# A change to a kernel

A Trainium2 kernel in raw Bass. Each change is traced through the code before it is run; then its result is given, and at the end why.

## The inputs

From the reference program:

~~~python
kernel_name = 'mk_xattn_ffn_d2_seqx_r8_f9e1e2'
~~~

The reference program's inputs, by name, type and shape:

~~~text
x: float32 [8, 128, 256]
ctx_2048: float32 [8, 128, 256]
L0_xattn_theta_w: float32 [64, 128]
L0_xattn_theta_b: float32 [64]
L0_xattn_phi_w: float32 [64, 128]
L0_xattn_phi_b: float32 [64]
L0_xattn_g_w: float32 [64, 128]
L0_xattn_g_b: float32 [64]
L0_xattn_ln_gamma: float32 [64, 256]
L0_xattn_ln_beta: float32 [64, 256]
L0_xattn_out_w: float32 [128, 64]
L0_xattn_out_b: float32 [128]
L0_ffn_w_gate: float32 [1024, 256]
L0_ffn_w_up: float32 [1024, 256]
L0_ffn_w_down: float32 [256, 1024]
L1_xattn_Wq: float32 [256, 256]
L1_xattn_bq: float32 [256]
L1_xattn_Wkv: float32 [256, 512]
L1_xattn_bkv: float32 [512]
L1_xattn_Wp: float32 [256, 256]
L1_xattn_bp: float32 [256]
L1_ffn_w1: float32 [1024, 256]
L1_ffn_b1: float32 [1024]
L1_ffn_gamma: float32 [1024]
L1_ffn_beta: float32 [1024]
L1_ffn_w2: float32 [256, 1024]
L1_ffn_b2: float32 [256]
~~~

## The kernel

This version passes the check below. Parts that the changes do not touch are left out, as marked.

~~~python
from contextlib import ExitStack
import numpy as np
import concourse.bass as bass
from concourse import mybir
ALU = mybir.AluOpType
ACT = mybir.ActivationFunctionType
AX = mybir.AxisListType
F32 = mybir.dt.float32
BF16 = mybir.dt.bfloat16
I16 = mybir.dt.int16
P = 128
T = 8
NP = T // 2
D = 256
F = 1024
FC = F // P
L = 64
H = 16
HD = D // H
NK = T * P
SLOT = 64
EPS = 1e-5
QMIN = 1e-8
LN255 = float(np.log(255.0))
# ... lines 25 to 32 stand in the diff
def by_dve(u):
    return u % MOVE_EVERY == 0
def moved_by_dve(u):
    return u // MOVE_EVERY + 1
def build(nc, x, ctx_in, att_w, out_w, gam_bet, cols, ident, hada, blk, rows, wide_rows, w_gate, w_up, w_down,
          wq, wkv, wp, w1, w2, out):
    with ExitStack() as stack:
        def sb(name, shape, dt=F32):
            return stack.enter_context(nc.sbuf_tensor(name, shape, dt))
        def sem(name):
            return stack.enter_context(nc.semaphore(name))
        xs = sb("xs", [P, T, D])
        cx = sb("cx", [P, T, D])
        xc = sb("xc", [P, T, D])
        x1 = sb("x1", [P, T, D])
        xn = sb("xn", [P, T, D])
        x2, x3 = xc, xs
        attw = sb("attw", [P, 3 * L])
        outw = sb("outw", [P, P])
        gb = sb("gb", [P, 2, D])
        col = sb("col", [P, 6])
        idf = sb("idf", [P, P])
        idb = sb("idb", [P, P], BF16)
        h256 = sb("h256", [P, 3, P])
        half_mean = sb("half_mean", [P, P])
        ones = sb("ones", [P, P])
        mhalf = sb("mhalf", [P, T])
# ... lines 60 to 63 left out
        wps = sb("wps", [P, 2, D])
# ... lines 65 to 71 left out
        mv = sb("mv", [P, 4, T, 2])
        ve = sb("ve", [P, 4, T])
        rstd = sb("rstd", [P, 4, T])
        small = sb("small", [P, 24, T])
        am, amr, sd, fac, ymx, ycl, yrc, yqs, ydq, nmr = (small[:, i, :] for i in range(10))
        ra = sb("ra", [P, 9 * 1024])
        thph = ra[:, 0:2048].rearrange("p (j n) -> p j n", j=NP)
        gsb = ra[:, 2048:2560].rearrange("p (b n) -> p b n", b=2)
        prob = ra[:, 2560:4608].rearrange("p (b n) -> p b n", b=2)
        probT = ra[:, 4608:6656].rearrange("p (b n) -> p b n", b=2)
        tx = ra[:, 6656:7168].rearrange("p (b n) -> p b n", b=2)
        hh = ra[:, 7168:7680].rearrange("p (b n) -> p b n", b=2)
        hh2 = ra[:, 7680:8192].rearrange("p (b n) -> p b n", b=2)
        kT = ra[:, 0:4096].bitcast(BF16).rearrange("p (j n) -> p j n", j=H // 2)
        qT = ra[:, 4096:8192].bitcast(BF16).rearrange("p (t j n) -> p t j n", t=T, j=H // 2)
        vq = ra[:, 8192:9216].bitcast(BF16).rearrange("p (t n) -> p t n", t=T)
        rb = sb("rb", [P, 12 * 1024])
        ctxT = rb[:, 0:2048].rearrange("p (c n) -> p c n", c=2)
        vT = rb[:, 2048:4096].rearrange("p (c n) -> p c n", c=2)
        vi = rb[:, 4096:5120].bitcast(I16).rearrange("p (c n) -> p c n", c=2)
        vb = rb[:, 5120:6144].bitcast(BF16).rearrange("p (c n) -> p c n", c=2)
        kb = rb[:, 6144:6656]
        ki = rb[:, 6656:6912].bitcast(I16)
        kh = rb[:, 7168:7680]
        kr1 = rb[:, 7680:8192]
        k3 = [rb[:, 8192 + 1024 * b:9216 + 1024 * b].bitcast(BF16) for b in range(2)]
        inter = rb[:, 0:8192].rearrange("p (v c n) -> p v c n", v=2, c=FC)
# ... lines 99 to 109 stand in the diff
        rowv.update({n: wide[:, F * i:F * i + F] for i, n in enumerate(WIDE_ROWS)})
        hC = [rb[:, 8192 + 1024 * b:9216 + 1024 * b] for b in range(2)]
        xqi = sb("xqi", [P, 2, 2 * D], I16)
        xqb = sb("xqb", [P, 2, 2 * D], BF16)
        xqT = sb("xqT", [P, 2, NK], BF16)
        sB = sb("sB", [P, NK])
        diag = sb("diag", [P, 2, P])
        gs = sb("gs", [P, 2, 512])
        sl = sb("sl", [P, 2, 512])
        yi = sB[:, :].bitcast(I16).rearrange("p (b n) -> p b n", b=2)
        yb = gs[:, :, :].rearrange("p b n -> p (b n)").bitcast(BF16).rearrange("p (b n) -> p b n", b=2)
        yT = sl[:, :, :].rearrange("p b n -> p (b n)").bitcast(BF16).rearrange("p (b n) -> p b n", b=2)
        nmax = sb("nmax", [P, 2, 4])
        psm = sb("psm", [P, 2, 4])
        prc = sb("prc", [P, 2, 4])
        mvt = sb("mvt", [P, 2, 2])
        mst = sb("mst", [P, 2, 4])
        ka = sb("ka", [P, 2 * H])
        ks = sb("ks", [P, 2 * H])
        kr = sb("kr", [P, 2 * H])
        sq = sb("sq", [P, T, H])
        va = sb("va", [P, 3, 2])
        nm = sb("nm", [P, 2])
        eb = sb("eb", [P, 2])
        es = sb("es", [P, 2, H])
        er = sb("er", [P, H])
        ps = stack.enter_context(nc.psum_tensor("ps", [P, 8 * 512], F32))
        def bank(b, n=1):
            return ps[:, b * 512:(b + n) * 512]
        def bank16(b):
            return bank(b).bitcast(BF16)
        ld_x = [sem(f"ld_x{j}") for j in range(NP)]
        ld_c = [sem(f"ld_c{j}") for j in range(NP)]
        ld_att, ld_const, ld_row, ld_kvw, ld_qpw = (sem(n) for n in
                                                    ("ld_att", "ld_const", "ld_row", "ld_kvw", "ld_qpw"))
        ld_wide = sem("ld_wide")
        ld_w = [sem(f"ld_w{i}") for i in range(5)]
        out_done = sem("out_done")
        const_set = sem("const_set")
        idb_set = sem("idb_set")
        xc_set = sem("xc_set")
        dve_link = sem("dve_link")
        pool_link = sem("pool_link")
        ln_stats, ln_rstd, ln_out = sem("ln_stats"), sem("ln_rstd"), sem("ln_out")
        w_abs, w_tot, w_scale, w_int, w_tern = (sem(n) for n in ("w_abs", "w_tot", "w_scale", "w_int", "w_tern"))
        a_thph, a_g, a_thph_sb, a_g_sb = sem("a_thph"), sem("a_g"), sem("a_thph_sb"), sem("a_g_sb")
        a_sc, a_max, a_exp, a_norm, a_pT, a_pT_act, a_pT_dve = (
            sem(n) for n in ("a_sc", "a_max", "a_exp", "a_norm", "a_pT", "a_pT_act", "a_pT_dve"))
        a_tx, a_tx_sb, a_mom, a_avg, a_var, a_rstd, a_h, a_w, a_x1 = (
            sem(n) for n in ("a_tx", "a_tx_sb", "a_mom", "a_avg", "a_var", "a_rstd", "a_h", "a_w", "a_x1"))
        c_t, c_t_sb, k_ps, k_hat, k_hi, k_three, k_tr, k_tr_sb = (
            sem(n) for n in ("c_t", "c_t_sb", "k_ps", "k_hat", "k_hi", "k_three", "k_tr", "k_tr_sb"))
        k_zero = sem("k_zero")
# ... lines 163 to 174 left out
        s_ps, s_max, s_bias, s_exp, s_round, s_tr, s_tr_dve, s_tr_act, s_av = (
            sem(n) for n in ("s_ps", "s_max", "s_bias", "s_exp", "s_round", "s_tr", "s_tr_dve", "s_tr_act", "s_av"))
        o_norm, o_tr, o_tr_sb, p_ps, x3_done, x2b = (
            sem(n) for n in ("o_norm", "o_tr", "o_tr_sb", "p_ps", "x3_done", "x2b"))
# ... lines 179 to 192 left out
        def _(sp):
# ... lines 194 to 201 left out
            sp.dma_start(wps[:, :, :], wp).then_inc(ld_qpw, 16)
# ... lines 203 to 208 left out
            for t in range(T):
                sp.wait_ge(q_tr_sb, t + 1)
                if t >= 2:
                    sp.wait_ge(s_ps, H * (t - 1))
                for e in range(2):
                    r = slice(SLOT * e, SLOT * e + SLOT)
                    sp.dma_start(qz[t % 2][r, :, e, :], qT[r, t, :, :]).then_inc(q_pad[t % 2], 16)
# ... lines 216 to 220 left out
        def _(pool):
# ... lines 222 to 226 left out
            def rsqrt(src, tmp, dst, n, done):
                link(nc.gpsimd.tensor_scalar(tmp, src, EPS, 1.0, ALU.add, ALU.mult))
# ... lines 229 to 239 left out
            for j in range(NP):
                pool.wait_ge(ld_x[j], 16)
                pool.wait_ge(ld_c[j], 16)
                nc.gpsimd.tensor_tensor(pair(xc, j), pair(xs, j), pair(cx, j), ALU.add).then_inc(xc_set, 1)
# ... lines 244 to 246 left out
            for b in range(2):
                v = k3[b].rearrange("p (a s d) -> p a s d", s=4, d=HD)
                nc.gpsimd.memset(v[:, :, 3, :], 0.0).then_inc(k_zero, 1)
            for j in range(NP):
                v = k3[j % 2].rearrange("p (a s d) -> p a s d", s=4, d=HD)
                pool.wait_ge(k_hi, j + 1)
                h3 = kh.rearrange("p (a d) -> p a d", d=HD)
                r3 = kr1.rearrange("p (a d) -> p a d", d=HD)
                link(nc.gpsimd.tensor_tensor(r3, h3, v[:, :, 0, :], ALU.subtract))
                link(nc.gpsimd.tensor_copy(v[:, :, 1, :], r3))
                nc.gpsimd.tensor_tensor(v[:, :, 2, :], r3, v[:, :, 1, :], ALU.subtract).then_inc(k_three, 1)
            for j in range(NP):
                ln(1, j)
            for hf in range(2):
                pool.wait_ge(gu_out, FC * (hf + 1))
                if hf == 1:
                    pool.wait_ge(mix_b, 1)
                    pool.wait_ge(mix_b_pool, 1)
                nc.gpsimd.tensor_tensor(mixed[:, 4:8, :], inter[:, hf, 0:4, :], inter[:, hf, 4:8, :],
                                        ALU.subtract).then_inc(mix_a_pool, 1)
                pool.wait_ge(mix_a_pool, hf + 1)
                pool.wait_ge(mix_a, hf + 1)
                iv = inter[:, hf, :, :].rearrange("p (a b c) n -> p a b (c n)", a=2, b=2)
                mx = mixed.rearrange("p (a b c) n -> p a b (c n)", a=2, b=2)
                nc.gpsimd.tensor_tensor(iv[:, :, 1, :], mx[:, :, 0, :], mx[:, :, 1, :],
                                        ALU.subtract).then_inc(mix_b_pool, 1)
            for j in range(NP):
                ln(2, j)
            for j in range(NP):
                pool.wait_ge(x2_done, 2 * j + 2)
                pool.wait_ge(ld_row, 16)
                nc.gpsimd.tensor_tensor(pair(x1, j), pair(x2, j),
                                        rowv["bp"].unsqueeze(1).to_broadcast([P, 2, D]), ALU.add).then_inc(x2b, 1)
            pool.wait_ge(q_ps, NP)
            nc.gpsimd.memset(rb[:, 0:2048], 0.0).then_inc(qz_zero, 1)
            for u in range(T * H):
                t, h = divmod(u, H)
                pool.wait_ge(s_max, u + 1)
                nc.gpsimd.tensor_scalar(eb[:, u % 2:u % 2 + 1], nm[:, u % 2:u % 2 + 1], sq[:, t, h:h + 1],
                                        LN255, ALU.mult, ALU.add).then_inc(s_bias, 1)
            for j in range(NP):
                ln(3, j)
            for j in range(NP):
                pool.wait_ge(x3_done, 2 * j + 2)
                nc.gpsimd.tensor_tensor(pair(x1, j), pair(x3, j),
                                        rowv["b2"].unsqueeze(1).to_broadcast([P, 2, D]), ALU.add).then_inc(x3b, 1)
            for t in range(T):
                pool.wait_ge(f_st, t + 1)
                rsqrt(ydq[:, t:t + 1], ve[:, 0, t:t + 1], yqs[:, t:t + 1], 1, f_rstd)
        @block.scalar
        def _(act):
            A = nc.scalar.activation
            act.dma_start(idf[:, :], ident).then_inc(ld_const, 16)
            act.dma_start(col[:, :], cols).then_inc(ld_const, 16)
            act.dma_start(gb[:, :, :], gam_bet).then_inc(ld_const, 16)
            act.dma_start(outw[:, :], out_w).then_inc(ld_const, 16)
            act.dma_start(half_mean[:, :], blk).then_inc(ld_const, 16)
            act.dma_start(h256[:, :, :], hada).then_inc(ld_const, 16)
            act.wait_ge(ld_const, 96)
            nc.scalar.activation(idb[:, :], idf[:, :], ACT.Copy).then_inc(idb_set, 1)
            def thph_out(j):
                act.wait_ge(a_thph, j + 1)
                b = bank(4 + j % 2)
                A(thph[:, j, 0:D], b[:, 0:D], ACT.Identity, bias=col[:, 0:1])
                A(thph[:, j, D:2 * D], b[:, D:2 * D], ACT.Identity, bias=col[:, 1:2]).then_inc(a_thph_sb, 1)
            def exps(j):
                act.wait_ge(a_max, j + 1)
                if j >= 2:
                    act.wait_ge(a_pT, j - 1)
                for i in range(4):
                    ins = A(prob[:, j % 2, D * i:D * i + D], bank(2 * (j % 2), 2)[:, D * i:D * i + D], ACT.Exp,
                            bias=nmax[:, j % 2, i:i + 1], accum_out=psm[:, j % 2, i:i + 1])
                ins.then_inc(a_exp, 1)
            def pT_out(j):
# ... lines 321 to 323 left out
                A(probT[:, j % 2, 0:512], bank(2 * (j % 2)), ACT.Copy).then_inc(a_pT_act, 1)
            def tx_out(j):
# ... lines 326 to 328 left out
                A(tx[:, j % 2, :], bank(7)[:, D * (j % 2):D * (j % 2) + D], ACT.Identity,
                  bias=col[:, 2:3]).then_inc(a_tx_sb, 1)
            def w_sums(i):
                act.wait_ge(ld_w[i], 16)
                A(tern[:, i, :], wslot(i), ACT.Abs, accum_out=wsum[:, i:i + 1]).then_inc(w_abs, 1)
            def w_round(i):
# ... lines 335 to 337 left out
                A(wint[:, :], wslot(i), ACT.Identity, scale=wrec[:, i:i + 1]).then_inc(w_int, 1)
# ... lines 339 to 354 left out
            def ctxT_out(j):
                act.wait_ge(c_t, j + 1)
                A(ctxT[:, :, D * j:D * j + D], bank(j % 2).rearrange("p (c n) -> p c n", c=2),
                  ACT.Copy).then_inc(c_t_sb, 1)
            def k_high(j):
# ... lines 360 to 363 left out
                v = k3[j % 2].rearrange("p (a s d) -> p a s d", s=4, d=HD)
                A(v[:, :, 0, :], kh.rearrange("p (a d) -> p a d", d=HD), ACT.Copy).then_inc(k_hi, 1)
            def kT_out(t):
# ... lines 367 to 369 left out
                A(kT[:, :, P * t:P * t + P], bank16(4 + t % 2).rearrange("p (j n) -> p j n", j=H // 2),
                  ACT.Copy).then_inc(k_tr_sb, 1)
            def vT_out(c):
                act.wait_ge(v_ps, c + 1)
                A(vT[:, c, :], bank(6, 2), ACT.Identity, bias=col[:, 4 + c:5 + c]).then_inc(v_sb, 1)
# ... lines 375 to 385 left out
            def sB_out(j):
                act.wait_ge(sb_ps, j + 1)
                A(sB[:, D * j:D * j + D], bank(2 + j % 2)[:, 0:D], ACT.Identity,
                  scale=wmean[:, GATE:GATE + 1]).then_inc(sb_done, 1)
            def silu(n):
# ... lines 391 to 393 left out
                A(sl[:, n % 2, :], gs[:, n % 2, :], ACT.Silu).then_inc(g_silu, 1)
            def y_round(t):
                act.wait_ge(y_scale, t + 1)
                if t >= 2:
                    act.wait_ge(y_bf, t - 1)
                A(yi[:, t % 2, :], bank(2 * (t % 2), 2), ACT.Identity, scale=yqs[:, t:t + 1]).then_inc(y_int, 1)
            for j in range(NP):
                sB_out(j)
            for n in range(2 * FC):
                silu(n)
            for t in range(T):
                y_round(t)
                if t in (1, 4):
                    i = 3 if t == 1 else 4
                    w_sums(i)
                    w_round(i)
            def n_out(j):
                act.wait_ge(n_tr, j + 1)
                A(xn3T[:, :, D * j:D * j + D], bank(j % 2).rearrange("p (c n) -> p c n", c=2),
                  ACT.Copy).then_inc(n_tr_sb, 1)
            def qT_out(t):
                act.wait_ge(q_tr, t + 1)
                A(qT[:, t, :, :], bank16(4 + t % 2).rearrange("p (j n) -> p j n", j=H // 2),
                  ACT.Copy).then_inc(q_tr_sb, 1)
            for j in range(NP):
                n_out(j)
                if j >= 1:
                    qT_out(2 * j - 2)
                    qT_out(2 * j - 1)
            qT_out(T - 2)
# ... lines 424 to 433 stand in the diff
                    if u >= 3:
# ... lines 435 to 451 stand in the diff
                    act.wait_ge(f_norm, t - 1)
                A(hB[t % 2], hA[t % 2], ACT.Gelu).then_inc(f_gelu, 1)
            def f_round(t):
                act.wait_ge(f_scale, t + 1)
                if t >= 2:
                    act.wait_ge(f_bf, t - 1)
                A(yi[:, t % 2, :], hC[t % 2], ACT.Identity, scale=yrc[:, t:t + 1]).then_inc(f_int, 1)
            for t in range(T + 1):
                if t < T:
                    gelu(t)
                if t >= 1:
                    f_round(t - 1)
        @block.vector
        def _(dve):
            V = nc.vector
            link_n = [0]
            def link(ins):
                link_n[0] += 1
                ins.then_inc(dve_link, 1)
                dve.wait_ge(dve_link, link_n[0])
            def ln_statistics(stage_i, j, src):
                for t in (2 * j, 2 * j + 1):
                    ins = V.bn_stats(st[:, t, 0, :], src[:, t, :])
                link(ins)
                for t in (2 * j, 2 * j + 1):
                    ins = V.bn_aggr(mv[:, stage_i, t, :], st[:, t, 0, :])
# ... lines 478 to 489 left out
            def a_maximum(j):
                dve.wait_ge(a_sc, j + 1)
                V.tensor_reduce(nmax[:, j % 2, :], bank(2 * (j % 2), 2).rearrange("p (i n) -> p i n", i=4), AX.X,
# ... lines 493 to 505 left out
            def a_moments(j):
# ... lines 507 to 510 left out
                V.scalar_tensor_tensor(out=mvt[:, j % 2, 1:2], in0=m, scalar=m, in1=mvt[:, j % 2, 1:2],
                                       op0=ALU.mult, op1=ALU.add).then_inc(a_mom, 1)
# ... lines 513 to 518 left out
            def a_affine(j):
# ... lines 520 to 524 left out
                link(V.scalar_tensor_tensor(out=hh2[:, j % 2, :], in0=hh[:, j % 2, :], scalar=s[:, 3:4],
                                            in1=gb[:, 1, :], op0=ALU.mult, op1=ALU.add))
# ... lines 527 to 529 left out
            def a_residual(j):
                dve.wait_ge(a_w, j + 1)
                dve.wait_ge(xc_set, j + 1)
                V.scalar_tensor_tensor(out=pair(x1, j), in0=bank(4, 2).rearrange("p (b n) -> p b n", b=2)[:, :, 0:D],
                                       scalar=col[:, 3:4], in1=pair(xc, j), op0=ALU.add,
                                       op1=ALU.add).then_inc(a_x1, 1)
# ... lines 536 to 573 left out
            def quantise_rows(psum, bias, j, factor, scale, out_i):
                b3 = bias.unsqueeze(1).to_broadcast([P, 2, D])
                link(V.tensor_tensor(kb.rearrange("p (b n) -> p b n", b=2), psum, b3, ALU.add))
                kb3 = kb.rearrange("p (a d) -> p a d", d=HD)
                link(V.tensor_reduce(ka[:, :], kb3, AX.X, ALU.max, apply_absolute_value=True))
                link(V.tensor_scalar(scale, ka[:, :], factor / 127.0, QMIN, ALU.mult, ALU.max))
                link(V.reciprocal(kr[:, :], scale))
                if factor != 1.0:
                    link(V.tensor_scalar(kr[:, :], kr[:, :], factor, None, ALU.mult))
                return V.tensor_tensor(out_i.rearrange("p (a d) -> p a d", d=HD), kb3,
                                       kr[:, :].unsqueeze(2).to_broadcast([P, 2 * H, HD]), ALU.mult)
            def k_quant(j):
# ... lines 586 to 591 left out
                V.tensor_tensor(kh.rearrange("p (a d) -> p a d", d=HD), ki.rearrange("p (a d) -> p a d", d=HD),
                                ks[:, :].unsqueeze(2).to_broadcast([P, 2 * H, HD]), ALU.mult).then_inc(k_hat, 1)
            def v_quant(c):
                dve.wait_ge(v_sb, c + 1)
                link(V.tensor_reduce(va[:, 0, c:c + 1], vT[:, c, :], AX.X, ALU.max, apply_absolute_value=True))
                link(V.tensor_scalar(va[:, 1, c:c + 1], va[:, 0, c:c + 1], 1.0 / 127.0, QMIN, ALU.mult, ALU.max))
                link(V.reciprocal(va[:, 2, c:c + 1], va[:, 1, c:c + 1]))
                link(V.tensor_scalar(vi[:, c, :], vT[:, c, :], va[:, 2, c:c + 1], None, ALU.mult))
                V.tensor_scalar(vb[:, c, :], vi[:, c, :], 127.0, -127.0, ALU.min, ALU.max).then_inc(v_q, 1)
            def v_out(c):
                dve.wait_ge(v_tr, c + 1)
                V.tensor_copy(vq[:, :, P * c:P * c + P],
                              bank16(6 + c).rearrange("p (t n) -> p t n", t=T)).then_inc(v_tr_sb, 1)
# ... lines 605 to 620 left out
            def quantise_tokens(j, levels, n):
                dve.wait_ge(ln_out, NP * (1 if levels == 128.0 else 3) + j + 1)
                tj = slice(2 * j, 2 * j + 2)
                link(V.tensor_reduce(am[:, tj], pair(xn, j), AX.X, ALU.max, apply_absolute_value=True))
# ... lines 625 to 637 left out
            def token_scales(j):
# ... lines 639 to 644 left out
                for i in range(2):
                    ins = V.tensor_scalar(diag[:, i, :], idf[:, :], sd[:, 2 * j + i:2 * j + i + 1], None, ALU.mult)
                ins.then_inc(d_diag, 1)
            for j in range(NP):
                dve.wait_ge(a_x1, j + 1)
                ln_statistics(1, j, x1)
            for j in range(NP):
                ln_apply(1, j, x1)
                quantise_tokens(j, 128.0, j)
                token_scales(j)
                if j >= 1:
                    xqT_out(j - 1, j - 1, bank16((j - 1) % 2)[:, 0:512])
            xqT_out(NP - 1, NP - 1, bank16((NP - 1) % 2)[:, 0:512])
            def g_scale(n):
                hf, c = divmod(n, FC)
                dve.wait_ge(gu_ps, n + 1)
                dve.wait_ge(sb_done, 2 * hf + 2)
                if n >= 2:
                    dve.wait_ge(g_silu, n - 1)
                V.tensor_tensor(gs[:, n % 2, :], bank(4 + n % 2), sB[:, 512 * hf:512 * hf + 512],
                                ALU.mult).then_inc(g_scaled, 1)
            def gu_product(n):
                hf, c = divmod(n, FC)
# ... lines 668 to 671 left out
                V.tensor_tensor(inter[:, hf, c, :], bank(6 + n % 2), sl[:, n % 2, :], ALU.mult).then_inc(gu_out, 1)
            def mix(hf):
                dve.wait_ge(gu_out, FC * (hf + 1))
                if hf == 1:
                    dve.wait_ge(mix_b_pool, 1)
                    dve.wait_ge(mix_b, 1)
                V.tensor_tensor(mixed[:, 0:4, :], inter[:, hf, 0:4, :], inter[:, hf, 4:8, :],
                                ALU.add).then_inc(mix_a, 1)
            def mix2(hf):
                dve.wait_ge(mix_a, hf + 1)
                dve.wait_ge(mix_a_pool, hf + 1)
                iv = inter[:, hf, :, :].rearrange("p (a b c) n -> p a b (c n)", a=2, b=2)
                mx = mixed.rearrange("p (a b c) n -> p a b (c n)", a=2, b=2)
                V.tensor_tensor(iv[:, :, 0, :], mx[:, :, 0, :], mx[:, :, 1, :], ALU.add).then_inc(mix_b, 1)
# ... lines 686 to 696 left out
            def y_scales(t):
                dve.wait_ge(y_ps, t + 1)
                c = slice(t, t + 1)
                link(V.tensor_reduce(ymx[:, c], bank(2 * (t % 2), 2), AX.X, ALU.max, apply_absolute_value=True))
# ... lines 701 to 709 left out
            def yT_out(t):
# ... lines 711 to 713 left out
                V.tensor_copy(yT[:, t % 2, :], bank16(4 + t % 2)).then_inc(y_tr_sb, 1)
            def y_residual(t):
                dve.wait_ge(dn_ps, t + 1)
                V.scalar_tensor_tensor(out=x2[:, t, :], in0=bank(6 + t % 2)[:, 0:D], scalar=ydq[:, t:t + 1],
                                       in1=x1[:, t, :], op0=ALU.mult, op1=ALU.add).then_inc(x2_done, 1)
# ... lines 719 to 724 left out
                    y_to_bf(t - 1)
                    yT_out(t - 1)
                if t >= 2:
                    y_residual(t - 2)
                if t == 2 or t == 5:
                    w_clip(3 if t == 2 else 4)
            def q_quant4(j):
                dve.wait_ge(q_ps, j + 1)
                link(quantise_rows(bank(2 + j % 2).rearrange("p (b n) -> p b n", b=2), rowv["bq"], j, 0.25,
                                   sq[:, 2 * j:2 * j + 2, :].rearrange("p t h -> p (t h)"), ki))
                if j >= 2:
                    dve.wait_ge(q_tr, 2 * (j - 1))
                v = k3[j % 2].rearrange("p (a s d) -> p a s d", s=4, d=HD)
                kq = ki.rearrange("p (a d) -> p a d", d=HD)
                for s in range(4):
                    ins = V.tensor_scalar(v[:, :, s, :], kq, 127.0, -127.0, ALU.min, ALU.max)
                ins.then_inc(q_four, 1)
            for j in range(NP):
                dve.wait_ge(x2_done, 2 * j + 2)
                ln_statistics(2, j, x2)
            for j in range(NP):
                ln_apply(2, j, x2)
            for j in range(NP):
                q_quant4(j)
            def o_scale(t):
                dve.wait_ge(s_av, H * t + H)
# ... lines 751 to 790 stand in the diff
            for j in range(NP):
                ln_apply(3, j, x3)
                quantise_tokens(j, 127.0, NP + j)
                tj = slice(2 * j, 2 * j + 2)
                link(V.tensor_scalar(sd[:, tj], am[:, tj], wmean[:, W1:W1 + 1], 1.0 / 127.0, ALU.mult, ALU.mult))
                if j >= 1:
                    xqT_out(j - 1, NP + j - 1, bank16(6 + (j - 1) % 2)[:, 0:512])
            xqT_out(NP - 1, 2 * NP - 1, bank16(6 + (NP - 1) % 2)[:, 0:512])
            dve.wait_ge(ld_wide, 16)
            def f_bias(t):
                dve.wait_ge(f_ps, t + 1)
                if t >= 2:
                    dve.wait_ge(f_gelu, t - 1)
                V.scalar_tensor_tensor(out=hA[t % 2], in0=bank(2 + 2 * (t % 2), 2), scalar=sd[:, t:t + 1],
                                       in1=rowv["b1"], op0=ALU.mult, op1=ALU.add).then_inc(f_h, 1)
            def f_stats(t):
                dve.wait_ge(f_gelu, t + 1)
                V.bn_stats(st[:, t, 0, :], hB[t % 2][:, 0:512])
                link(V.bn_stats(st[:, t, 1, :], hB[t % 2][:, 512:1024]))
                link(V.bn_aggr(mv[:, 0, t, :], st[:, t, :, :].rearrange("p a b -> p (a b)")))
                V.tensor_copy(ydq[:, t:t + 1], mv[:, 0, t, 1:2]).then_inc(f_st, 1)
            def f_affine(t):
                if t >= 2:
                    dve.wait_ge(f_int, t - 1)
                link(V.scalar_tensor_tensor(out=hC[t % 2], in0=hB[t % 2], scalar=mv[:, 0, t, 0:1],
                                            in1=rowv["gamma"], op0=ALU.subtract, op1=ALU.mult))
                dve.wait_ge(f_rstd, t + 1)
                link(V.scalar_tensor_tensor(out=hC[t % 2], in0=hC[t % 2], scalar=yqs[:, t:t + 1],
                                            in1=rowv["beta"], op0=ALU.mult, op1=ALU.add))
                c = slice(t, t + 1)
                V.tensor_reduce(ymx[:, c], hC[t % 2], AX.X, ALU.max, apply_absolute_value=True).then_inc(f_norm, 1)
# ... lines 822 to 831 left out
            def fT_out(t):
# ... lines 833 to 835 left out
                V.tensor_copy(yT[:, t % 2, :], bank16(t % 2)).then_inc(f_tr_sb, 1)
            def f_residual(t):
                dve.wait_ge(f_dn, t + 1)
                dve.wait_ge(x3b, t // 2 + 1)
                V.scalar_tensor_tensor(out=xn[:, t, :], in0=bank(6 + t % 2)[:, 0:D],
                                       scalar=fac[:, t:t + 1], in1=x1[:, t, :], op0=ALU.mult,
                                       op1=ALU.add).then_inc(f_out, 1)
# ... lines 843 to 855 left out
        def _(pe):
            M = nc.tensor.matmul
            TR = nc.tensor.transpose
            def project(j):
# ... lines 860 to 866 left out
                for i in range(2):
                    M(b[L * i:L * i + L, 0:D], attw[:, 0:L], cx[:, 2 * j + i, :], start=True, stop=True)
                for i in range(2):
                    ins = M(b[L * i:L * i + L, D:2 * D], attw[:, L:2 * L], xn[:, 2 * j + i, :], start=True, stop=True)
                ins.then_inc(a_thph, 1)
            def values1(j):
# ... lines 873 to 875 left out
                for i in range(2):
                    for s in range(2):
                        o = (2 * i + s) * L
                        ins = M(g[:, o:o + L], xn[:, 2 * j + i, P * s:P * s + P], attw[:, 2 * L:3 * L],
                                start=True, stop=True)
                ins.then_inc(a_g, 1)
            def scores1(j):
# ... lines 883 to 887 left out
                for i in range(2):
                    r = slice(L * i, L * i + L)
                    for s in range(2):
                        o = (2 * i + s) * D
                        ins = M(b[:, o:o + D], thph[r, j, P * s:P * s + P], thph[r, j, D:2 * D], start=True, stop=True)
                ins.then_inc(a_sc, 1)
            def prob_transposes(j):
# ... lines 895 to 897 left out
                for i in range(2):
                    for s in range(2):
                        for c in range(2):
                            o = (2 * i + s) * D + P * c
                            ins = TR(b[:, o:o + P], prob[:, j % 2, (2 * i + c) * D + P * s:(2 * i + c) * D + P * s + P],
                                     idf[:, :])
                ins.then_inc(a_pT, 1)
            def attend1(j):
# ... lines 906 to 911 left out
                for i in range(2):
                    for s in range(2):
                        ins = M(b[L * i:L * i + L, :], gsb[:, j % 2, (2 * i + s) * L:(2 * i + s) * L + L],
                                probT[:, j % 2, (2 * i + s) * D:(2 * i + s) * D + D], start=(s == 0), stop=(s == 1))
                ins.then_inc(a_tx, 1)
            def average(j):
# ... lines 918 to 922 left out
                M(bank(6)[:, D * (j % 2):D * (j % 2) + 2], half_mean[:, :], mvt[:, j % 2, :], start=True,
                  stop=True).then_inc(a_avg, 1)
            def project_out(j):
# ... lines 926 to 930 left out
                for i in range(2):
                    r = slice(L * i, L * i + L)
                    ins = M(bank(4 + i)[:, 0:D], outw[r, :], hh[r, j % 2, :], start=True, stop=True)
# ... lines 934 to 959 left out
            def ctx_transposes(j):
                if j >= 2:
                    pe.wait_ge(c_t_sb, j - 1)
                for c in range(2):
                    for i in range(2):
                        ins = TR(bank(j % 2)[:, D * c + P * i:D * c + P * i + P], cx[:, 2 * j + i, P * c:P * c + P],
                                 idf[:, :])
                ins.then_inc(c_t, 1)
            def v_project(c):
# ... lines 969 to 975 left out
                for hf in range(2):
                    for k in range(2):
                        ins = M(bank(6 + hf), wkvs[:, k, D + P * c:D + P * c + P],
                                ctxT[:, k, 512 * hf:512 * hf + 512], start=(k == 0), stop=(k == 1))
                ins.then_inc(v_ps, 1)
            def v_transposes(c):
                pe.wait_ge(v_q, c + 1)
                pe.wait_ge(v_sb, 2)
                for t in range(T):
                    ins = TR(bank16(6 + c)[:, P * t:P * t + P], vb[:, c, P * t:P * t + P], idb[:, :])
                ins.then_inc(v_tr, 1)
            def k_project(j):
                if j >= 2:
                    pe.wait_ge(k_hat, j - 1)
                for i in range(2):
                    t = 2 * j + i
                    for k in range(2):
                        ins = M(bank(2 + j % 2)[:, D * i:D * i + D], ctxT[:, k, P * t:P * t + P], wkvs[:, k, 0:D],
                                start=(k == 0), stop=(k == 1))
                ins.then_inc(k_ps, 1)
            def head_transposes(t, src, ready, freed, freed_at, done):
# ... lines 997 to 1000 left out
                for jj in range(H // 2):
                    o = (t % 2) * 1024 + jj * P
                    ins = TR(bank16(4 + t % 2)[:, jj * P:jj * P + P], src[:, o:o + P], idb[:, :])
# ... lines 1004 to 1020 left out
            def w_total(i):
                pe.wait_ge(w_abs, i + 1)
                pe.wait_ge(const_set, 1)
                M(bank(7)[:, 256 + i:257 + i], ones[:, :], wsum[:, i:i + 1], start=True, stop=True).then_inc(w_tot, 1)
# ... lines 1025 to 1027 left out
            def token_transposes(j, n, b):
# ... lines 1029 to 1031 left out
                for c in range(2):
                    for i in range(2):
                        ins = TR(b[:, D * c + P * i:D * c + P * i + P], xqb[:, n % 2, D * i + P * c:D * i + P * c + P],
                                 idb[:, :])
                ins.then_inc(xq_tr, 1)
            def gate_scale(j):
# ... lines 1038 to 1040 left out
                for i in range(2):
                    ins = M(bank(2 + j % 2)[:, P * i:P * i + P], ones[:, :], diag[:, i, :], start=True, stop=True)
                ins.then_inc(sb_ps, 1)
            def gate_up(n):
                hf, c = divmod(n, FC)
                if c == 0:
                    pe.wait_ge(xq_tr_sb, 2 * hf + 2)
                if n >= 2:
                    pe.wait_ge(gu_out, n - 1)
                for w, b in ((GATE, 4), (UP, 6)):
                    for k in range(2):
                        ins = M(bank(b + n % 2), tern[:, w, F * k + P * c:F * k + P * c + P],
                                xqT[:, k, 512 * hf:512 * hf + 512], start=(k == 0), stop=(k == 1))
                ins.then_inc(gu_ps, 1)
            def hadamard(t):
                hf = t // 4
                if t % 4 == 0:
                    pe.wait_ge(mix_b, hf + 1)
                    pe.wait_ge(mix_b_pool, hf + 1)
                if t >= 2:
                    pe.wait_ge(y_int, t - 1)
                for cp in range(FC // 2):
                    for i in range(2):
                        ins = M(bank(2 * (t % 2), 2)[:, D * cp:D * cp + D],
                                inter[:, hf, 2 * cp + i, P * (t % 4):P * (t % 4) + P],
                                h256[:, i:i + 2, :] if i else h256[:, 0:2, :], start=(i == 0), stop=(i == 1))
                ins.then_inc(y_ps, 1)
            def wide_transposes(t, ready, freed, b, done):
# ... lines 1069 to 1071 left out
                for c in range(FC):
                    ins = TR(b[:, P * c:P * c + P], yb[:, t % 2, P * c:P * c + P], idb[:, :])
                ins.then_inc(done, 1)
            def down(t, w, ready, freed, b, done):
# ... lines 1076 to 1078 left out
                for c in range(FC):
                    ins = M(b, yT[:, t % 2, P * c:P * c + P], tern[:, w, D * c:D * c + D], start=(c == 0),
# ... lines 1081 to 1083 left out
            for j in range(NP):
                token_transposes(j, j, bank16(j % 2)[:, 0:512])
# ... lines 1086 to 1093 left out
            for t in range(T + 2):
# ... lines 1095 to 1098 left out
                if t == 1 or t == 4:
# ... lines 1100 to 1103 left out
                    M(bank(7)[:, 256 + i:257 + i], ones[:, :], wsum[:, i:i + 1], start=True,
                      stop=True).then_inc(w_tot, 1)
                if 1 <= t <= T:
                    if t == 1:
                        pe.wait_ge(w_tern, 3)
                    wide_transposes(t - 1, y_bf, y_tr_sb, bank16(4 + (t - 1) % 2), y_tr)
# ... lines 1110 to 1112 left out
            def n_transposes(j):
                pe.wait_ge(ln_out, 2 * NP + j + 1)
                if j >= 2:
                    pe.wait_ge(n_tr_sb, j - 1)
                for c in range(2):
                    for i in range(2):
                        ins = TR(bank(j % 2)[:, D * c + P * i:D * c + P * i + P], xn[:, 2 * j + i, P * c:P * c + P],
                                 idf[:, :])
                ins.then_inc(n_tr, 1)
            def q_project(j):
                pe.wait_ge(ld_qpw, 32)
                pe.wait_ge(n_tr_sb, j + 1)
                if j >= 2:
                    pe.wait_ge(q_four, j - 1)
                for i in range(2):
                    t = 2 * j + i
                    for k in range(2):
                        ins = M(bank(2 + j % 2)[:, D * i:D * i + D], xn3T[:, k, P * t:P * t + P], wqs[:, k, :],
                                start=(k == 0), stop=(k == 1))
                ins.then_inc(q_ps, 1)
            for j in range(NP):
                n_transposes(j)
                q_project(j)
                if j >= 1:
                    for i in range(2):
                        t = 2 * (j - 1) + i
                        head_transposes(t, k3[(j - 1) % 2], q_four, q_tr_sb, t - 1, q_tr)
            for t in (T - 2, T - 1):
                head_transposes(t, k3[(NP - 1) % 2], q_four, q_tr_sb, t - 1, q_tr)
            def scores(u):
# ... lines 1143 to 1152 stand in the diff
                if by_dve(u):
                    pe.wait_ge(s_tr_dve, moved_by_dve(u))
                else:
# ... lines 1156 to 1184 stand in the diff
            pe.wait_ge(x2_done, T)
            for u in range(U + AV_LAG):
                if u < U:
                    scores(u)
                if 0 <= u - TR_LAG < U:
# ... lines 1190 to 1201 stand in the diff
                    pe.wait_ge(f_h, t - 1)
                for hf in range(2):
                    for k in range(2):
                        ins = M(bank(2 + 2 * (t % 2) + hf), xqT[:, k, P * t:P * t + P],
                                tern[:, W1, F * k + 512 * hf:F * k + 512 * hf + 512], start=(k == 0), stop=(k == 1))
                ins.then_inc(f_ps, 1)
            pe.wait_ge(x3_done, T)
            pe.wait_ge(w_tern, 5)
            for j in range(NP):
                token_transposes(j, NP + j, bank16(6 + j % 2)[:, 0:512])
            for t in range(T + 1):
                if t < T:
                    widen(t)
                if t >= 1:
                    wide_transposes(t - 1, f_bf, f_tr_sb, bank16((t - 1) % 2), f_tr)
                    if t == 1:
                        pe.wait_ge(xq_tr_sb, 2 * NP)
                    down(t - 1, W2, f_tr_sb, f_out, bank(6 + (t - 1) % 2)[:, 0:D], f_dn)
def kernel(**inputs):
    import concourse.bacc as bacc
    from concourse.bass_utils import run_bass_kernel_spmd
    a = {k: np.ascontiguousarray(v) for k, v in inputs.items()}
    f32 = np.float32
    def chunks(w, n):
        return np.ascontiguousarray(w.reshape(n, P, -1).transpose(1, 0, 2))
    def twice(v):
# ... lines 1228 to 1260 left out
~~~

## The check

Each version is built for the chip and then run in the instruction-level simulator with its race detector on. The run must end, and the outputs must be finite and agree with the reference within bounds. A version can fail by a data race, a semaphore race, a deadlock, NaN or inf, wrong values, a read of memory that it has not written, or a refusal by the build. The simulator fills memory that was never written with NaN and refuses most reads of bytes that still belong to an earlier tile.

## Change 1, to the kernel above

~~~diff
--- before.py
+++ after.py
@@ -25,8 +25,10 @@
 TINY = 2.0 ** -100
 U = T * H
 RND_LAG = 2
-TR_LAG = 3
-AV_LAG = 5
+MOVE_LAG = 3
+TR_LAG = 5
+AV_LAG = 7
+O_LAG = 6
 MOVE_EVERY = 4
 ROWS = ["bq", "bk", "bp", "b2"]
 WIDE_ROWS = ["b1", "gamma", "beta"]
@@ -99,11 +101,11 @@
         mixed = rb[:, 8192:12288].rearrange("p (c n) -> p c n", c=FC)
         xn3T = rb[:, 0:2048].rearrange("p (c n) -> p c n", c=2)
         esc = [rb[:, 8192 + 512 * b:8704 + 512 * b].bitcast(I16) for b in range(3)]
-        rq = [rb[:, 9728 + 512 * b:10240 + 512 * b].bitcast(BF16) for b in range(2)]
+        rq = [rb[:, b:b + 512].bitcast(BF16) for b in (9728, 10240, 7680)]
         rT = [rb[:, 10752 + 512 * b:11264 + 512 * b].bitcast(BF16) for b in range(3)]
         qz = [rb[:, 1024 * b:1024 * b + 1024].bitcast(BF16).rearrange("p (j e n) -> p j e n", e=2, n=P) for b in range(2)]
-        osb = rb[:, 7168:7424]
-        oT = rb[:, 7424:7680].rearrange("p (c n) -> p c n", c=2)
+        osb = rb[:, 2048:4096].rearrange("p (t n) -> p t n", t=T)
+        oT = rb[:, 7168:7680].rearrange("p (b c n) -> p b c n", b=2, c=2)
         hA = [rb[:, 1024 * b:1024 * b + 1024] for b in range(2)]
         hB = [rb[:, 2048 + 1024 * b:3072 + 1024 * b] for b in range(2)]
         wide = rb[:, 4096:7168]
@@ -424,10 +426,12 @@
             qT_out(T - 1)
             def o_out(t):
                 act.wait_ge(o_tr, t + 1)
+                if t >= 2:
+                    act.wait_ge(p_ps, t - 1)
                 for c in range(2):
-                    ins = A(oT[:, c, :], bank(6 + t % 2)[:, D + P * c:D + P * c + P], ACT.Identity, scale=va[:, 1, c:c + 1])
+                    ins = A(oT[:, t % 2, c, :], bank(t % 2)[:, P * c:P * c + P], ACT.Identity, scale=va[:, 1, c:c + 1])
                 ins.then_inc(o_tr_sb, 1)
-            for u in range(U + TR_LAG + 2):
+            for u in range(U + MOVE_LAG):
                 if u < U:
                     t, h = divmod(u, H)
                     act.wait_ge(s_bias, u + 1)
@@ -435,17 +439,16 @@
                         act.wait_ge(s_round, u - 2)
                     if h == 0 and t >= 2:
                         act.wait_ge(o_norm, t - 1)
-                    A(esc[u % 3], bank(2 * (u % 2), 2), ACT.Exp, bias=eb[:, u % 2:u % 2 + 1], scale=sq[:, t, h:h + 1],
+                    A(esc[u % 3], bank(2 * (u % 3), 2), ACT.Exp, bias=eb[:, u % 2:u % 2 + 1], scale=sq[:, t, h:h + 1],
                       accum_out=es[:, t % 2, h:h + 1]).then_inc(s_exp, 1)
-                w = u - TR_LAG
+                w = u - MOVE_LAG
                 if 0 <= w < U and not by_dve(w):
                     act.wait_ge(s_tr, w + 1)
                     if w >= 3:
                         act.wait_ge(s_av, w - 2)
-                    A(rT[w % 3].bitcast(F32), bank(4 + w % 2), ACT.Copy).then_inc(s_tr_act, 1)
-                if u >= H + AV_LAG + 1 and (u - AV_LAG - 1) % H == 0:
-                    o_out((u - AV_LAG - 1) // H - 1)
-            o_out(T - 1)
+                    A(rT[w % 3].bitcast(F32), bank(6), ACT.Copy).then_inc(s_tr_act, 1)
+            for t in range(T):
+                o_out(t)
             def gelu(t):
                 act.wait_ge(f_h, t + 1)
                 if t >= 2:
@@ -751,40 +754,37 @@
                 if t >= 1:
                     dve.wait_ge(o_norm, t)
                 link(V.reciprocal(er[:, :], es[:, t % 2, :]))
-                if t >= 1:
-                    dve.wait_ge(o_tr, t)
-                V.tensor_tensor(osb.rearrange("p (h d) -> p h d", h=H),
-                                bank(6 + t % 2)[:, 0:D].rearrange("p (h d) -> p h d", h=H),
+                V.tensor_tensor(osb[:, t, :].rearrange("p (h d) -> p h d", h=H),
+                                bank(7)[:, 0:D].rearrange("p (h d) -> p h d", h=H),
                                 er[:, :].unsqueeze(2).to_broadcast([P, H, HD]), ALU.mult).then_inc(o_norm, 1)
             def o_residual(t):
                 dve.wait_ge(p_ps, t + 1)
                 dve.wait_ge(x2b, t // 2 + 1)
-                V.tensor_tensor(x3[:, t, :], bank(6 + t % 2)[:, 0:D], x1[:, t, :], ALU.add).then_inc(x3_done, 1)
-            for u in range(U + TR_LAG + 2):
+                V.tensor_tensor(x3[:, t, :], bank(2 + t % 2)[:, 0:D], x1[:, t, :], ALU.add).then_inc(x3_done, 1)
+            for u in range(U + MOVE_LAG):
                 if u < U:
                     dve.wait_ge(s_ps, u + 1)
                     if u >= 2:
                         dve.wait_ge(s_bias, u - 1)
-                    V.tensor_reduce(nm[:, u % 2:u % 2 + 1], bank(2 * (u % 2), 2), AX.X, ALU.max,
+                    V.tensor_reduce(nm[:, u % 2:u % 2 + 1], bank(2 * (u % 3), 2), AX.X, ALU.max,
                                     negate=True).then_inc(s_max, 1)
                 w = u - RND_LAG
                 if 0 <= w < U:
                     dve.wait_ge(s_exp, w + 1)
-                    if w >= 2:
-                        dve.wait_ge(s_tr, w - 1)
-                    V.tensor_scalar(rq[w % 2], esc[w % 3], 255.0, TINY, ALU.min, ALU.max).then_inc(s_round, 1)
-                w = u - TR_LAG
+                    if w >= 3:
+                        dve.wait_ge(s_tr, w - 2)
+                    V.tensor_scalar(rq[w % 3], esc[w % 3], 255.0, TINY, ALU.min, ALU.max).then_inc(s_round, 1)
+                w = u - MOVE_LAG
                 if 0 <= w < U and by_dve(w):
                     dve.wait_ge(s_tr, w + 1)
                     if w >= 3:
                         dve.wait_ge(s_av, w - 2)
-                    V.tensor_copy(rT[w % 3], bank16(4 + w % 2)).then_inc(s_tr_dve, 1)
-                if u >= H + AV_LAG and (u - AV_LAG) % H == 0:
-                    o_scale((u - AV_LAG) // H - 1)
-                if u >= H + AV_LAG + 3 and (u - AV_LAG - 3) % H == 0:
-                    o_residual((u - AV_LAG - 3) // H - 1)
+                    V.tensor_copy(rT[w % 3], bank16(6)).then_inc(s_tr_dve, 1)
+                if u >= H + O_LAG and (u - O_LAG) % H == 0:
+                    o_scale((u - O_LAG) // H - 1)
             o_scale(T - 1)
-            o_residual(T - 1)
+            for t in range(T):
+                o_residual(t)
             for j in range(NP):
                 dve.wait_ge(x3_done, 2 * j + 2)
                 ln_statistics(3, j, x3)
@@ -1143,10 +1143,10 @@
                 t, h = divmod(u, H)
                 if h == 0:
                     pe.wait_ge(q_pad[t % 2], 32 * (t // 2 + 1))
-                if u >= 2:
-                    pe.wait_ge(s_exp, u - 1)
+                if u >= 3:
+                    pe.wait_ge(s_exp, u - 2)
                 for hf in range(2):
-                    ins = M(bank(2 * (u % 2) + hf), qz[t % 2][:, h // 2, h % 2, :], kT[:, h // 2, 512 * hf:512 * hf + 512],
+                    ins = M(bank(2 * (u % 3) + hf), qz[t % 2][:, h // 2, h % 2, :], kT[:, h // 2, 512 * hf:512 * hf + 512],
                             start=True, stop=True)
                 ins.then_inc(s_ps, 1)
             def moved(u):
@@ -1156,29 +1156,33 @@
                     pe.wait_ge(s_tr_act, u + 1 - moved_by_dve(u))
             def round_transposes(u):
                 pe.wait_ge(s_round, u + 1)
-                if u >= 2:
-                    moved(u - 2)
+                if u >= 1:
+                    moved(u - 1)
                 for c in range(T):
-                    ins = TR(bank16(4 + u % 2)[:, P * c:P * c + P], rq[u % 2][:, P * c:P * c + P], idb[:, :])
+                    ins = TR(bank16(6)[:, P * c:P * c + P], rq[u % 3][:, P * c:P * c + P], idb[:, :])
                 ins.then_inc(s_tr, 1)
             def attend(u):
                 t, h = divmod(u, H)
                 moved(u)
-                if h == 0 and t >= 2:
-                    pe.wait_ge(x3_done, t - 1)
+                if h == 0 and t >= 1:
+                    pe.wait_ge(o_norm, t)
                 for c in range(T):
-                    ins = M(bank(6 + t % 2)[:, HD * h:HD * h + HD], rT[u % 3][:, P * c:P * c + P],
+                    ins = M(bank(7)[:, HD * h:HD * h + HD], rT[u % 3][:, P * c:P * c + P],
                             vq[:, c, HD * h:HD * h + HD], start=(c == 0), stop=(c == T - 1))
                 ins.then_inc(s_av, 1)
             def o_transposes(t):
                 pe.wait_ge(o_norm, t + 1)
+                if t >= 2:
+                    pe.wait_ge(o_tr_sb, t - 1)
                 for c in range(2):
-                    ins = TR(bank(6 + t % 2)[:, D + P * c:D + P * c + P], osb[:, P * c:P * c + P], idf[:, :])
+                    ins = TR(bank(t % 2)[:, P * c:P * c + P], osb[:, t, P * c:P * c + P], idf[:, :])
                 ins.then_inc(o_tr, 1)
             def o_project(t):
                 pe.wait_ge(o_tr_sb, t + 1)
+                if t >= 2:
+                    pe.wait_ge(x3_done, t - 1)
                 for k in range(2):
-                    ins = M(bank(6 + t % 2)[:, 0:D], oT[:, k, :], wps[:, k, :], start=(k == 0), stop=(k == 1))
+                    ins = M(bank(2 + t % 2)[:, 0:D], oT[:, t % 2, k, :], wps[:, k, :], start=(k == 0), stop=(k == 1))
                 ins.then_inc(p_ps, 1)
             pe.wait_ge(q_four, NP)
             pe.wait_ge(q_tr_sb, T)
@@ -1190,12 +1194,12 @@
                     round_transposes(u - TR_LAG)
                 if 0 <= u - AV_LAG < U:
                     attend(u - AV_LAG)
-                if u >= H + AV_LAG + 1 and (u - AV_LAG - 1) % H == 0:
-                    o_transposes((u - AV_LAG - 1) // H - 1)
-                if u >= H + AV_LAG + 2 and (u - AV_LAG - 2) % H == 0:
-                    o_project((u - AV_LAG - 2) // H - 1)
-            o_transposes(T - 1)
-            o_project(T - 1)
+            pe.wait_ge(s_exp, U)
+            for t in range(T + 1):
+                if t < T:
+                    o_transposes(t)
+                if t >= 1:
+                    o_project(t - 1)
             def widen(t):
                 pe.wait_ge(xq_tr_sb, NP + t // 2 + 1)
                 if t >= 2:
~~~

### Trace

1. Hunks, in the diff's order.
- Constants: RND_LAG stays 2, MOVE_LAG=3, TR_LAG 5, AV_LAG 7, O_LAG 6.
- Buffers: `rq` becomes three (9728, 10240, 7680), `osb` becomes 2048:4096 for 8 tokens, `oT` becomes 7168:7680 with two slots.
- Scalar: `o_out` reads bank t%2 and waits p_ps; the exp reads banks 2*(u%3); the copy to `rT` reads bank 6; all `o_out` calls move behind the loop.
- Vector: `o_scale` reads bank 7 and loses its o_tr wait; `o_residual` reads bank 2+t%2 and moves to the tail; the max reads banks 2*(u%3); rounding uses rq[w%3]; the copy reads bank 6.
- TensorE: scores go to banks 2*(u%3) and wait s_exp u-2; transposes go to bank 6; attend goes to bank 7; the output transposes and projections move to the tail.

2. SBUF layout. `esc` ends at 9728, rq[0] and rq[1] end at 10752, and `rT` ends at 12288. rq[2] is 7680:8192, between `oT` and `esc`. `osb` is 8*256=2048 floats and `oT` is 2*2*128=512, so both views fit. `wide` is 4096:7168 and meets none of them. The old holder of 2048:4096 and 7680:8192 is `inter`. TensorE reads it in `hadamard`, and Vector has passed `dve.wait_ge(y_ps, t + 1)` for t=7 by then. `hB` takes 2048:4096 later, behind f_h, which follows `pe.wait_ge(x3_done, T)`. No overlap is live.

3. PSUM at loop entry. Banks 4-5 held the q transposes, closed by `pe.wait_ge(q_tr_sb, T)`. Banks 2-3 held q_ps, closed by q_four NP. Banks 0-1 were read by `n_out`, closed by n_tr_sb 4 in `q_project(3)`. Banks 6-7 held the down products, closed by x2_done T. Scores for u=0,1,2 in banks 0-5 are therefore clean.

4. Are score banks reused safely? scores(3) writes banks 0-1 after s_exp 1, so exp(0) is finished. exp(0) waited s_bias 1, which needs s_max 1, so max(0) is finished too. At u=64 the wait is s_exp 62, so exp(61) is finished, and 61%3 = 64%3. At u=127 it is s_exp 125, exp(124). The banks are safe.

5. Bank 6 now has one slot. Transposes(u) wait `moved(u - 1)`. For u-1=4, by_dve holds and the wait is s_tr_dve 2. For u-1=5 it is s_tr_act 6-2=4, the acts being 1,2,3,5. The counts match. rq[w%3] is rewritten after s_tr w-2, meaning tr(w-3). rT[w%3] waits s_av w-2, meaning av(w-3). esc[u%3] waits s_round u-2, meaning round(u-3). All three agree with depth 3.

6. Bank 7. `o_scale(t)` waits s_av 16t+16, and attend for the next token's h==0 waits o_norm t+1, in terms of the token just scaled. Each head's start=True clears bits in the bank but not data, and the heads' groups are sequential on disjoint columns, so finished sums stay.

7. Does the loop deadlock? At TensorE trip u, scores(u) needs exp(u-3), whose queue predecessor is at most move(u-7), fed by tr(u-7) on trip u-2. tr(u-5) needs round(u-5) and move(u-6), both in trip u-3 of the other engines; move(u-6) needs tr(u-6) from trip u-1. attend(u-7) needs move(u-7). For `o_scale(0)` at Vector u=22: max(22) needs scores(22), round(20) needs tr(17) on TensorE trip 22, and w=19 is not by_dve. attend(15) is on TensorE trip 22 and its needs lie behind. attend(16) on trip 23 waits for o_norm 1, which is then reachable. No cycle appears.

8. The small buffers keep depth 2 while scores now run three deep. `nm[:, u % 2]` is rewritten by max(u) after `dve.wait_ge(s_bias, u - 1)`, so bias(u-2) has read it. That one closes.

9. `eb[:, u % 2:u % 2 + 1]` is written by GpSimd, whose only wait is `pool.wait_ge(s_max, u + 1)`. It is read by exp(u-2) on Scalar as `bias=eb[:, u % 2:u % 2 + 1]`. What orders exp(u-2) before bias(u)? In the old code s_max u+1 implied s_ps u+1, and scores(u) waited s_exp u-1, so exp(u-2) was done. Now scores(u) waits s_exp u-2, which covers only exp(u-3).
- Trip u=2: scores(2) has no exp wait. Vector has done max(0), max(1), no round (w=-1 at trip 1), then max(2) after s_ps 3 and s_bias 1. GpSimd then writes eb[0] for u=2, while exp(0) may still be reading eb[0].
- Middle, u=50: max(50) comes before round(48) within its trip. The latest exp wait on Vector is round(47) with s_exp 48, meaning exp(47). TensorE gives s_exp 48 as well. exp(48) reads eb[0] and bias(50) writes it, with nothing between.
- Last, u=127: only exp(124) is known; exp(125) shares eb[1].
- bias(u-1) on GpSimd waits s_max u and adds nothing. The s_bias wait in Vector covers GpSimd only. The other TensorE waits concern older units.
The Trainium skill's overview says engines run in parallel and synchronize only through semaphores, so this pair is unordered.

10. Remaining places. `es` by t%2 is guarded by o_norm t-1. Tail: `pe.wait_ge(s_exp, U)` frees banks 0-5. o_transposes(t) waits o_tr_sb t-1, o_project(t) waits x3_done t-1, and `o_out` waits p_ps t-1 for the `oT` slot. All match depth 2. The operands stay legal, since GpSimd touches no PSUM.

11. Weighing: the layout, banks, counts and progress hold. The one fault is the write-after-read on `eb`, whose order is missing at u=2, 50 and 127 among others. An ordering-based detector should report it whatever the timing. The values may well come out right, because two maxima usually take longer than one exp, but the race would be met first. The forecast is a data race.

Verdict before the run: it fails with a data race (chance of passing: 5 in 100).

### Result

The version failed with a data race.

~~~text
RaceCondition: Single-core race (core 0)
WRITE(eb) without proper synchronization with prior op READ(eb) which is Activation instruction #108, but this WRITE is only synchronized with Activation instructions through #107.
Prior Instruction I-800 : ACT Activation wait:S[s_bias]>=1 out=[dt.int16@rb_set+16384:[[24576, 128], [1, 1024]], dt.float32@es_set:[[32, 128], [1, 1]]] in=[dt.float32@ps_set:[[4096, 128], [1, 1024]], dt.float32@eb_set:[[2, 128], [1, 1]], dt.float32@sq_set:[[128, 128], [1, 1]], 0] func=ActivationFunctionType.Exp  update:S[s_exp]++1
Current Instruction I-261 :  PL TensorScalarPtr wait:S[s_max]>=3 out=[dt.float32@eb_set:[[2, 128], [1, 1]]] in=[dt.float32@nm_set:[[2, 128], [1, 1]], dt.float32@sq_set+2:[[128, 128], [1, 1]], 5.541263545158426] op0=AluOpType.mult reverse0=False op1=AluOpType.add reverse1=False apply_transpose=False is_tensor_scalar_addr=False is_scalar_tensor_tensor=False is_tensor_tensor_scan=False negate_second_output=False  update:S[s_bias]++1
~~~

## Trying a fix

Step 9 found this fault. The message's write I-261 at s_max>=3 is the bias for u=2; the read I-800, Activation #108, is exp(0). Scores three deep prove only exp(u-3), so `eb` needs three columns; a new s_exp wait on GpSimd would restore depth two.

~~~diff
--- before.py
+++ after.py
@@ -133,5 +133,5 @@
         va = sb("va", [P, 3, 2])
         nm = sb("nm", [P, 2])
-        eb = sb("eb", [P, 2])
+        eb = sb("eb", [P, 3])
         es = sb("es", [P, 2, H])
         er = sb("er", [P, H])
@@ -285,5 +285,5 @@
                 t, h = divmod(u, H)
                 pool.wait_ge(s_max, u + 1)
-                nc.gpsimd.tensor_scalar(eb[:, u % 2:u % 2 + 1], nm[:, u % 2:u % 2 + 1], sq[:, t, h:h + 1],
+                nc.gpsimd.tensor_scalar(eb[:, u % 3:u % 3 + 1], nm[:, u % 2:u % 2 + 1], sq[:, t, h:h + 1],
                                         LN255, ALU.mult, ALU.add).then_inc(s_bias, 1)
             for j in range(NP):
@@ -440,5 +440,5 @@
                     if h == 0 and t >= 2:
                         act.wait_ge(o_norm, t - 1)
-                    A(esc[u % 3], bank(2 * (u % 3), 2), ACT.Exp, bias=eb[:, u % 2:u % 2 + 1], scale=sq[:, t, h:h + 1],
+                    A(esc[u % 3], bank(2 * (u % 3), 2), ACT.Exp, bias=eb[:, u % 3:u % 3 + 1], scale=sq[:, t, h:h + 1],
                       accum_out=es[:, t % 2, h:h + 1]).then_inc(s_exp, 1)
                 w = u - MOVE_LAG
~~~

With three columns, bias(u) overwrites what exp(u-3) read. scores(u) waits for s_exp u-2, which covers that exp, and the order reaches GpSimd through s_ps and s_max. `nm` keeps two columns, closed by s_bias. No wait is added, so no new deadlock arises. The extra column costs four bytes per partition; the remaining risk is a second fault in the tail or a left-out line that the first race hid. Chance of passing: 90 in 100.

The patched version passed the check.

The run confirms that three `eb` columns remove the reported race and that no further fault follows in the simulator; the patched version was not run on a chip. The patch cures the fault without adding a wait: the reuse distance of `eb` now equals that of the score banks. It gives up one column of space per partition and undoes no line of the change. The three hunks were tested only together. The other repair named above, a GpSimd wait for `s_exp` u-1 before bias(u), would hold only `eb` at depth two: `scores` would still wait for `s_exp` u-2, so the score banks would stay three deep. That repair was not run.

## Why change 1 failed

The deciding rule is in the Trainium skill's architecture overview: engines synchronize only through semaphores. Before the change `pe.wait_ge(s_exp, u - 1)` in `scores` ordered the two-column reuse indirectly, through `s_ps` and `s_max`; GpSimd had no wait of its own for the reader. A chip could overwrite the bias before or while exp reads it and give a wrong exponent; how often is not run.

The trace in hindsight. The forecast of a data race was right, by the real cause. Step 9 decided it and holds, its first trip included.

Recounted and found to hold: s_exp 62 at u=64 and 125 at u=127, s_tr_act 4 for unit 5, and `o_scale(0)` at u=22.

The patched version's pass in the simulator agrees with steps 2 to 7 and 10 on layout, banks and progress. Step 2 leans on the call of `y_scales`, which is left out. Step 11's remark that two maxima usually outlast one exp is a guess, not run.

To carry over. When a pipeline gets more slots and the producer's wait is loosened to match, list every side buffer that keeps its old depth and check whether the old wait was what ordered its rewrite after its last reader on another engine.
